# A change to a kernel

A Trainium2 kernel in raw Bass. Each change is traced through the code before it is run; then its result is given, and at the end why.

## The inputs

The reference program's inputs, by name, type and shape:

~~~text
x: float32 [16, 128, 256]
ctx_512: float32 [16, 128, 64]
L0_attn_conv_w: float32 [8192, 1, 4]
L0_attn_w_qkv: float32 [256, 8192]
L0_attn_w_z: float32 [256, 4096]
L0_attn_w_b: float32 [256, 32]
L0_attn_w_a: float32 [256, 32]
L0_attn_w_out: float32 [4096, 256]
L0_attn_dt_bias: float32 [32]
L0_attn_A_log: float32 [32]
L0_attn_norm_w: float32 [128]
L0_ffn_Wr: float32 [256, 7]
L0_ffn_br: float32 [7]
L0_ffn_gate_bias: float32 [7]
L0_ffn_Wup: float32 [7, 256, 256]
L0_ffn_bup: float32 [7, 256]
L0_ffn_Wgate: float32 [7, 256, 256]
L0_ffn_bgate: float32 [7, 256]
L0_ffn_Wdown: float32 [7, 256, 256]
L0_ffn_bdown: float32 [7, 256]
L0_ffn_Wsu: float32 [256, 256]
L0_ffn_bsu: float32 [256]
L0_ffn_Wsg: float32 [256, 256]
L0_ffn_bsg: float32 [256]
L0_ffn_Wsd: float32 [256, 256]
L0_ffn_bsd: float32 [256]
~~~

## The kernel

This version passes the check below. Parts that the changes do not touch are left out, as marked.

~~~python
import concourse.bass as bass
from concourse import mybir
from contextlib import ExitStack
B, S, H = 16, 128, 256
HV, HK = 32, 16
NSTEP = 4 * HK
LAG3, LAG4 = 8, 9
EARLY = 5
SLOTS = 9
RING = 12
NT = NSTEP + LAG4
NEG = -1.0e30
C_ONE, C_NW, C_M2, C_MQ, C_M1, C_PH, C_MH = 0, 1, 2, 3, 7, 9, 13
C_DG, C_NK, C_R2, C_SK, C_NQ, C_SS, C_RR, C_XS = 184, 24, 32, 144, 48, 96, 112, 128
# ... lines 15 to 58 left out
def decoder_layer(nc, x, ctx_kv, conv_w, w_qkv, w_z, w_b, w_a, w_out, dt_bias, a_log, norm_w,
# ... lines 60 to 67 left out
    with st:
# ... lines 69 to 76 left out
        def at(t, off, dims, p0=0, pn=128):
            w = width[t.name]
            return bass.AP(t, p0 * w + off, [[w, pn]] + [list(d) for d in dims])
# ... lines 80 to 82 left out
        def ps(i, off=0, dims=((1, 512),), p0=0, pn=128):
            return at(PS[i], off, dims, p0, pn)
        sem = {k: st.enter_context(nc.semaphore("s_" + k)) for k in SEMS}
# ... lines 86 to 92 left out
        Y = sb("Y", B, H)
# ... lines 94 to 96 left out
        U1 = sb("U1", 8, 32)
# ... lines 98 to 100 left out
        A1 = sb("A1", 2, 4, 128)
        A2 = sb("A2", 2, 4, 128)
        SQ = sb("SQ", 4, 2, 128)
        Q2 = sb("Q2", 4, 128)
# ... lines 105 to 111 left out
        CW = sb("CW", 64, 4)
        IDN = sb("IDN", 128)
        TRI = sb("TRI", 128)
        SM = sb("SM", 208)
# ... lines 116 to 129 left out
        one = at(SM, C_ONE, [[1, 1]])
# ... lines 131 to 149 left out
        with nc.Block() as block:
            @block.sync
            def _(sp):
# ... lines 153 to 163 left out
                def load_kq(hk):
                    if hk:
                        sp.wait_ge(sem["lo_kq"], hk)
                    for i, c in enumerate((HK * 128 + hk * 128, hk * 128)):
                        sp.dma_start(at(WR, W_KQ + i * 128, [[256, 2], [1, 128]]),
                                     w_qkv[:, c:c + 128].rearrange("(k p) n -> p k n", p=128)).then_inc(sem["ld_kq"], 16)
# ... lines 170 to 182 left out
                def load_wo(hk):
                    if hk >= 2:
                        sp.wait_ge(sem["out_mm"], 2 * (4 * (hk - 2) + 3) + 2)
# ... lines 186 to 238 left out
                load_kq(0)
# ... lines 240 to 249 left out
                for n in range(NT):
                    m, k = n - LAG3, n - LAG4
# ... lines 252 to 262 stand in the diff
                    if 0 <= vn < NSTEP:
                        load_ta(vn)
# ... lines 265 to 268 left out
                        load_rows(n + 2)
                    if 0 <= k < NSTEP and k % 4 == 3 and k // 4 + 2 < HK:
# ... lines 271 to 278 stand in the diff
                        sp.wait_ge(sem["kq_mm"], 2 * NSTEP)
                        sp.wait_ge(sem["bp"], 2 * NSTEP)
# ... lines 281 to 303 left out
            def _(pool):
# ... lines 305 to 313 left out
                def scale_wo(hk):
# ... lines 315 to 318 left out
                    pool.tensor_scalar(w, w, at(SM, C_NW, [[1, 1]]), 1.0, ALU.mult, ALU.mult).then_inc(sem["wo_scaled"], 1)
                def decay(n):
                    hk, g = divmod(n, 4)
                    o = (n % 2) * 1024
                    ap3 = at(EB, o, [[512, 2], [128, 4], [1, 128]])
                    pool.wait_ge(ld_rows[n % 2], 32 * (n // 2 + 1))
                    if n == 0:
                        pool.wait_ge(sem["sp"], 12)
                    pool.tensor_tensor(ap3, ap3, at(HJ, 4 * g * 32 + 2 * hk, [[1, 2], [32, 4], [0, 128]]),
                                       ALU.add).then_inc(sem["dec"], 1)
                    ap2 = at(EB, o, [[128, 8], [1, 128]])
                    pool.wait_ge(sem["dec"], 2 * n + 1)
                    pool.affine_select(out=ap2, in_=ap2, compare_op=ALU.is_ge, fill=NEG, base=0, pattern=[[0, 8], [1, 128]],
                                       channel_multiplier=-1).then_inc(sem["dec"], 1)
                def block_keys(b):
                    for hf in range(2):
# ... lines 335 to 340 left out
                        pool.tensor_tensor(at(KB, hf * 2048, [[128, 16], [1, 128]]),
                                           at(X, 512 + (b % 2) * 256 + hf * 128, [[0, 16], [1, 128]]),
                                           q(Q_MK, [[1, 16], [0, 128]]), ALU.mult).then_inc(sem["kb"], 1)
# ... lines 344 to 347 left out
                pool.memset(one, 1.0).then_inc(cst, 1)
                pool.memset(at(SM, C_M2, [[1, 1]]), 1.0).then_inc(cst, 1)
                select(at(SM, C_M2, [[1, 1]]), [[0, 1]], -64, 1, 0.0, ALU.is_ge, 7)
                pool.memset(at(SM, C_PH, [[1, 4]]), 0.5).then_inc(cst, 1)
                pool.memset(at(SM, C_MH, [[1, 8]]), -0.5).then_inc(cst, 1)
                pool.wait_ge(cst, 9)
# ... lines 354 to 359 stand in the diff
                    s1, s3, sv = n < NSTEP, 0 <= m < NSTEP, 0 <= vn < NSTEP
                    if n % 4 == 3 and n + 1 < NSTEP:
                        split_lo("kq", W_KQ, n // 4 + 1)
                    if s1:
# ... lines 364 to 368 left out
                        pool.tensor_tensor(at(Q2, 0, [[1, 512]]), qh, qh, ALU.mult).then_inc(sem["sq"], 1)
# ... lines 370 to 372 left out
                        pool.tensor_tensor(at(SM, C_SK + (n % 8) * 4, [[1, 4]]), at(SM, C_NK, [[1, 4]]),
                                           at(SM, C_PH, [[1, 4]]), ALU.pow).then_inc(sem["sk"], 1)
                    if sv and vn % 4 == 3 and vn + 1 < NSTEP:
# ... lines 376 to 386 stand in the diff
                        scale_wo(1)
                    if s3:
                        xs, rr, szp = at(SM, C_XS, [[1, 8]]), at(SM, C_RR, [[1, 8]]), at(SZ, (m % 2) * 1024, [[128, 8], [1, 128]])
                        xs2 = at(SM, C_XS, [[2, 4], [1, 2]])
                        pool.wait_ge(sem["ss"], m + 1)
                        pool.tensor_scalar(xs, at(SM, C_SS, [[1, 8]]), 1.0 / 128, 1.0, ALU.mult, ALU.mult).then_inc(sem["xs"], 1)
                        pool.wait_ge(sem["xs"], 2 * m + 1)
                        pool.wait_ge(sem["nq"], m + 1)
                        pool.tensor_tensor(xs2, xs2, at(SM, C_NQ + (m % RING) * 4, [[1, 4], [0, 2]]), ALU.add).then_inc(sem["xs"], 1)
                        pool.wait_ge(sem["xs"], 2 * m + 2)
                        pool.tensor_tensor(rr, xs, at(SM, C_MH, [[1, 8]]), ALU.pow).then_inc(sem["rr"], 1)
                        pool.wait_ge(sem["rr"], m + 1)
                        pool.tensor_tensor(szp, szp, at(SM, C_RR, [[1, 8], [0, 128]]), ALU.mult).then_inc(sem["on"], 1)
                    if NSTEP - 4 <= k < NSTEP:
                        g = k % 4
                        pool.wait_ge(sem["ln_v"], g + 1)
                        pool.tensor_tensor(q(Q_RS + 4 * g, [[1, 4]]), q(Q_RS + 4 * g, [[1, 4]]), at(SM, C_MH, [[1, 4]]),
                                           ALU.pow).then_inc(sem["ln_pow"], 1)
                    if m == NSTEP - 2:
# ... lines 406 to 408 left out
                        pool.wait_ge(sem["kq_mm"], 2 * NSTEP)
# ... lines 410 to 423 left out
                for kind, a, i in mixed_steps():
                    if kind == "n":
                        block_keys(a)
                    elif kind == "v" and i == 7:
                        pool.wait_ge(sem["ln0"], 4 * a + 3)
                        pool.tensor_tensor(q(Q_RS2, [[1, 1]]), q(Q_RS2, [[1, 1]]), at(SM, C_MH, [[1, 1]]),
                                           ALU.pow).then_inc(sem["pow0"], 1)
                    elif kind == "f":
                        for b in range(4 * a, 4 * a + 4):
                            rs = q(Q_RS2 + 50 + b % 4, [[1, 1]])
                            pool.wait_ge(sem["ln1"], 4 * b + 3)
                            pool.tensor_tensor(rs, rs, at(SM, C_MH, [[1, 1]]), ALU.pow).then_inc(sem["pow1"], 1)
            @block.scalar
            def _(act):
                def split_hi(name, off, j):
# ... lines 439 to 445 left out
                    act.activation(at(WH, off, [[1, 512]]), at(WR, off, [[1, 512]]), ACT.Copy).then_inc(sem["hi_" + name], 1)
                def kq_tap3(n):
# ... lines 448 to 453 stand in the diff
                        act.wait_ge(sem["kq_proj"], 2 * n + 1 + i)
                        act.activation(at(kq_buf(n), i * 512, [[1, 512]]), ps(i), ACT.Copy,
                                       scale=at(CW, tile * 4 + 3, [[1, 1]])).then_inc(sem["kq_tap3"], 1)
                def decay_exp(n):
                    act.wait_ge(sem["dec"], 2 * n + 2)
                    act.activation(at(EB, (n % 2) * 1024, full), at(EB, (n % 2) * 1024, full), ACT.Exp).then_inc(sem["dec_exp"], 1)
                def x1_T(b):
# ... lines 461 to 463 left out
                    if b == 0:
                        act.wait_ge(sem["inv"], INV_OPS * HK)
                    act.activation(at(X, (b % 2) * 256, [[1, 256]]), ps(4, 0, [[1, 256]]), ACT.Copy,
                                   scale=8.0 ** -0.5).then_inc(sem["x1_T"], 1)
                    if b >= 2:
                        act.wait_ge(sem["kb"], 2 * (b - 1))
                    act.activation(at(X, 512 + (b % 2) * 256, [[1, 256]]), ps(4, 256, [[1, 256]]), ACT.Copy).then_inc(sem["x1_T"], 1)
                for i in range(8):
                    act.wait_ge(sem["x_raw"], i + 1)
                    act.activation(at(XH, i * 512, [[1, 512]]), at(BP, i * 512, [[1, 512]]), ACT.Copy).then_inc(sem["x_hi"], 1)
# ... lines 474 to 479 left out
                act.activation(at(SZ, 1024, full), at(SZ, 1024, full), ACT.Exp, scale=-1.0).then_inc(sem["pre"], 1)
                act.activation(at(SM, C_AL, [[1, 32]]), at(SM, C_AL, [[1, 32]]), ACT.Exp).then_inc(sem["pre"], 1)
                act.wait_ge(sem["sp"], 1)
                act.activation(at(X, 0, full), at(TM, 0, full), ACT.Ln).then_inc(sem["pre"], 1)
                for n in range(NT):
                    m, k = n - LAG3, n - LAG4
                    vn = m + 1
                    s1, s3, s4, sv = n < NSTEP, 0 <= m < NSTEP, 0 <= k < NSTEP, 0 <= vn < NSTEP
                    if n % 4 == 3 and n + 1 < NSTEP:
                        split_hi("kq", W_KQ, n // 4 + 1)
                    if s3:
# ... lines 491 to 495 left out
                    if s1:
                        act.wait_ge(sem["kq_conv"], 6 * n + 6)
                        act.activation(at(kq_buf(n), 0, full), at(kq_buf(n), 0, full), ACT.Silu).then_inc(sem["kq_silu"], 1)
                        if n < EARLY:
                            kq_tap3(n + 1)
                    if s3:
                        act.wait_ge(sem["t64"], m + 1)
                        act.activation(at(TA, 0, [[64, 8], [1, 32]], 32, 32), ps(6, 256, [[1, 256]], 32, 32),
                                       ACT.Copy).then_inc(sem["t64_sb"], 1)
                    if sv:
                        if vn:
                            act.wait_ge(sem["v_tr"], 2 * vn)
                        for i in range(2):
                            act.wait_ge(sem["v_proj"], 2 * vn + 1 + i)
                            act.activation(at(A2, i * 512, [[1, 512]]), ps(i), ACT.Copy,
                                           scale=at(CW, (32 + 2 * (vn // 4) + i) * 4 + 3, [[1, 1]])).then_inc(sem["v_tap3"], 1)
                    if s3:
                        act.wait_ge(sem["u2"], m + 1)
                        act.activation(at(U2, 0, [[1, 512]], 64, 64), ps(7, 0, [[1, 512]], 64, 64), ACT.Copy,
                                       scale=-1.0).then_inc(sem["u2_sb"], 1)
# ... lines 516 to 527 stand in the diff
                        split_hi("z", W_Z, 0)
# ... lines 529 to 541 stand in the diff
                        for i in range(2):
                            act.wait_ge(sem["d_mm"], 2 * m + 1 + i)
                            act.activation(at(DL, i * 512, [[1, 512]]), ps(4 + i), ACT.Copy).then_inc(sem["delta"], 1)
# ... lines 545 to 547 left out
                    if EARLY <= n and n + 1 < NSTEP:
                        kq_tap3(n + 1)
                    if sv:
# ... lines 551 to 553 left out
                        for b in range(4):
                            act.wait_ge(sem["v_tr"], 2 * vn + 1 + b // 2)
                            act.activation(at(VV, b * 256, [[1, 256]]), ps(4 + b // 2, (b % 2) * 256, [[1, 256]]), ACT.Copy,
                                           scale=at(SM, C_SK + (vn % 8) * 4 + b, [[1, 1]])).then_inc(sem["vv"], 1)
                    if s3:
# ... lines 559 to 562 left out
                        for pr in pr8:
                            t = act.activation(at(DL, pr * 128, [[1, 128]]), at(SZ, (m % 2) * 1024 + pr * 128, [[1, 128]]),
                                               ACT.Square, accum_out=at(SM, C_SS + pr, [[1, 1]]))
                        t.then_inc(sem["ss"], 1)
                    if m == NSTEP - 1:
                        act.wait_ge(sem["ld_ctx"], 16)
                        act.wait_ge(sem["o_mm"], 2 * (NSTEP - 7) + 2)
                        for g in range(4):
                            act.activation(at(BP, 8 * g, [[32, 128], [1, 8]]), at(TI, 0, [[8, 128], [1, 8]]),
                                           ACT.Copy).then_inc(sem["ctx_rep"], 1)
                        x1_T(0)
                for kind, a, i in mixed_steps():
# ... lines 575 to 582 left out
                    elif kind == "w" and i % 2:
# ... lines 584 to 586 left out
                        act.activation(at(WT, i * 512, [[1, 512]]), ps(5 + i % 3), ACT.Copy).then_inc(sem["wt_act"], 1)
                    elif kind == "n":
                        x1_T(a)
                    elif kind == "r0":
                        for kt in range(2):
# ... lines 592 to 594 left out
                            act.activation(at(x2_buf(a), kt * 512, [[1, 512]]), ps(2 + kt), ACT.Copy).then_inc(sem["x2_T"], 1)
                    elif kind == "r2":
                        act.wait_ge(sem["route"], 22 * a + 19)
                        act.activation(q(Q_T, [[8, 4], [1, 7]]), q(Q_G, [[8, 4], [1, 7]]), ACT.Exp).then_inc(sem["route_exp"], 1)
                    elif kind == "r3":
# ... lines 600 to 602 left out
                        act.activation(at(U2, 0, [[1, 512]], 0, 8), ps(2, 0, [[1, 512]], 0, 8), ACT.Copy).then_inc(sem["p_T"], 1)
# ... lines 604 to 618 left out
            def _(dve):
                def tap(name, n, buf, tiles, s):
                    for i, tile in enumerate(tiles):
# ... lines 622 to 626 left out
                        dve.scalar_tensor_tensor(acc, ps(i, 0, [[128, 4], [1, 128 - s]]), at(CW, tile * 4 + 3 - s, [[1, 1]]), acc,
                                                 ALU.mult, ALU.add).then_inc(sem[name + "_conv"], 1)
                def kq_tap(n, s):
                    tap("kq", n, kq_buf(n), (HK + n // 4, n // 4), s)
# ... lines 631 to 633 left out
                def inverse(j):
                    dve.wait_ge(sem["ld_xb"], 16 * (j + 1))
                    if j:
# ... lines 637 to 643 stand in the diff
                        nb, blk = 16 // s, 66 * s
                        for it in range(min(nb, s)):
                            if nb <= s:
                                o, xo, to = it * s ** 3, it * blk + s, it * blk
                                dims = ([[s * s, s], [s, s], [1, s]], [[1, s], [0, s], [32, s]], [[0, s], [32, s], [1, s]])
                            else:
                                o, xo, to = it * s * s, s + it, 0
                                dims = ([[s ** 3, nb], [s, s], [1, s]], [[blk, nb], [0, s], [32, s]], [[blk, nb], [32, s], [1, s]])
# ... lines 652 to 663 stand in the diff
                                dims = ([[s * s, s], [s, s], [1, s]], [[1, s], [0, s], [32, s]], [[0, s], [1, s], [s, s]])
                            else:
                                o, xo, to = it * s * s, s * 33 + it, 0
                                dims = ([[s ** 3, nb], [s, s], [1, s]], [[blk, nb], [0, s], [32, s]], [[s * s, nb], [1, s], [s, s]])
# ... lines 668 to 691 stand in the diff
                        dve.tensor_tensor(at(TM, 0, [[16 * kn, 4], [kn, 16], [1, kn]]),
# ... lines 693 to 712 stand in the diff
                        dve.wait_ge(sem["kq_mm"], 2 * NSTEP)
                    for b in range(4 * g, 4 * g + 4):
                        t = dve.bn_stats(q(Q_ST + 6 * b, [[1, 6]]), y_row(b))
# ... lines 716 to 721 left out
                    dve.tensor_scalar(q(Q_RS + 4 * g, [[1, 4]]), q(Q_AG + 8 * g + 1, [[2, 4]]), 1e-5, None,
                                      ALU.add).then_inc(sem["ln_v"], 1)
                def apply_x1(g):
                    dve.wait_ge(sem["ln_pow"], g + 1)
                    for b in range(4 * g, 4 * g + 4):
                        dve.tensor_scalar(y_row(b), y_row(b), q(Q_AG + 2 * b, [[1, 1]]), q(Q_RS + b, [[1, 1]]),
                                          ALU.subtract, ALU.mult).then_inc(sem["x1"], 1)
                def norm_rows(b, stats, aggr, rs, ln, power):
# ... lines 730 to 733 left out
                    dve.tensor_scalar(q(rs, [[1, 1]]), q(aggr + 1, [[1, 1]]), 1e-5, None, ALU.add).then_inc(ln, 1)
                    dve.wait_ge(power, b + 1)
                    dve.tensor_scalar(y_row(b), y_row(b), q(aggr, [[1, 1]]), q(rs, [[1, 1]]), ALU.subtract,
                                      ALU.mult).then_inc(ln, 1)
# ... lines 738 to 750 left out
                for half in range(2):
                    dve.wait_ge(sem["ba_ps"], half + 1)
                    dve.tensor_scalar(at(SZ, half * 512, [[64, 8], [1, 32]]), ps(half, 0, [[64, 8], [1, 32]]), -1.0, None,
                                      ALU.mult).then_inc(sem["ab"], 1)
                    dve.tensor_tensor(at(SZ, half * 512 + 32, [[64, 8], [1, 32]]), ps(half, 32, [[64, 8], [1, 32]]),
                                      at(SM, C_DT, [[0, 8], [1, 32]]), ALU.add).then_inc(sem["ab"], 1)
# ... lines 757 to 759 left out
                dve.tensor_scalar(tm, az, 1.0, None, ALU.add).then_inc(spl, 1)
                dve.wait_ge(pre, 4)
                dve.tensor_scalar(tm, tm, -1.0, None, ALU.add).then_inc(spl, 1)
# ... lines 763 to 765 left out
                dve.tensor_tensor(tm, tm, tiny, ALU.add).then_inc(spl, 1)
                dve.tensor_tensor(lnx, lnx, tiny, ALU.add).then_inc(spl, 1)
# ... lines 768 to 770 left out
                dve.tensor_tensor(az, az, lnx, ALU.mult).then_inc(spl, 1)
                dve.wait_ge(spl, 7)
                dve.tensor_tensor(az, az, tm, ALU.mult).then_inc(spl, 1)
                dve.wait_ge(spl, 8)
                dve.scalar_tensor_tensor(at(SZ, 0, full), at(SZ, 0, full), 0.0, az, ALU.max, ALU.add).then_inc(spl, 1)
                dve.wait_ge(spl, 9)
                dve.scalar_tensor_tensor(at(TM, 0, [[32, 16], [1, 32]]), at(SZ, 32, [[64, 16], [1, 32]]), -1.0,
                                         at(SM, C_AL, [[0, 16], [1, 32]]), ALU.mult, ALU.mult).then_inc(spl, 1)
# ... lines 779 to 781 left out
                dve.scalar_tensor_tensor(at(HJ, 0, [[32, 16], [1, 32]]), at(TM, 512, [[32, 16], [1, 32]]), -1.0,
                                         at(SZ, 0, [[64, 16], [1, 32]]), ALU.mult, ALU.subtract).then_inc(spl, 1)
# ... lines 784 to 786 left out
                for n in range(NT):
                    m, k = n - LAG3, n - LAG4
# ... lines 789 to 835 stand in the diff
                                dve.wait_ge(sem["kq_mm"], 2 * n + 1 + b // 2)
                            dve.scalar_tensor_tensor(at(SQ, b * 256, [[1, 128]]), ps(2 + b // 2, (b % 2) * 256, [[1, 128]]), 1.0, idn,
                                                     ALU.mult, ALU.mult, accum_out=at(SM, C_DG + b, [[1, 1]])).then_inc(sem["dg"], 1)
# ... lines 839 to 841 left out
                        dve.tensor_scalar(at(SM, C_NK, [[1, 4]]), at(SM, C_DG, [[1, 4]]), 1e-6, None, ALU.add).then_inc(sem["nk"], 1)
                        dve.wait_ge(sem["nk"], n + 1)
                        if n:
                            dve.wait_ge(sem["kqs"], 4 * n)
                        dve.reciprocal(at(SM, C_R2, [[1, 4]]), at(SM, C_NK, [[1, 4]])).then_inc(sem["r2"], 1)
                    if s3:
                        dve.wait_ge(sem["tt128"], m + 1)
                        dve.tensor_copy(at(TTF, 64, [[128, 8], [1, 64]], 0, 64),
# ... lines 850 to 856 stand in the diff
                        if n >= SLOTS:
                            dve.wait_ge(sem["o_mm"], 2 * (n - SLOTS) + 2)
                        for v in range(2):
                            dve.tensor_tensor(slot(n, v * 256, [[512, 4], [128, 2], [1, 128]]),
# ... lines 861 to 876 stand in the diff
                            dve.wait_ge(sem["o_mm"], 2 * m + 1 + i)
# ... lines 878 to 885 stand in the diff
                        apply_x1(3)
                    if m == NSTEP - 1:
# ... lines 888 to 894 left out
                def top(f, c):
# ... lines 896 to 900 left out
                    dve.tensor_tensor(r(Q_T), r(Q_T), q(Q_W8, [[0, 4], [1, 7]]), ALU.mult).then_inc(rt, 1)
# ... lines 902 to 906 left out
                    dve.scalar_tensor_tensor(r(Q_BG), r(f), NEG, r(Q_BG), ALU.mult, ALU.add).then_inc(rt, 1)
                for kind, a, i in mixed_steps():
# ... lines 909 to 919 left out
                    elif kind == "v" and i == 7:
# ... lines 921 to 924 left out
                        dve.tensor_tensor(q(Q_XO, [[8, 32], [1, 8]]), ps(4, 0, [[9, 32], [1, 8]]), q(Q_RC, [[1, 32], [0, 8]]),
                                          ALU.mult).then_inc(att, 1)
                        dve.wait_ge(att, 3 * a + 2)
                        dve.tensor_tensor(y_row(a), y_row(a), q(Q_XO, [[1, 256]]), ALU.add).then_inc(att, 1)
                        dve.wait_ge(att, 3 * a + 3)
                        norm_rows(a, Q_ST2, Q_AG2, Q_RS2, sem["ln0"], sem["pow0"])
                    elif kind == "r1":
                        c = 22 * a
                        dve.wait_ge(sem["gate_mm"], a + 1)
                        dve.tensor_tensor(r(Q_G), ps(1, 0, [[8, 4], [1, 7]]), q(Q_BR, [[0, 4], [1, 7]]), ALU.add).then_inc(rt, 1)
                        dve.wait_ge(rt, c + 1)
                        dve.tensor_tensor(r(Q_BG), r(Q_G), q(Q_GB, [[0, 4], [1, 7]]), ALU.add).then_inc(rt, 1)
# ... lines 937 to 941 left out
                        dve.tensor_tensor(r(Q_F1), r(Q_F1), r(Q_F2), ALU.add).then_inc(rt, 1)
                        dve.wait_ge(rt, c + 15)
                        dve.tensor_scalar(r(Q_F1), r(Q_F1), -NEG, NEG, ALU.mult, ALU.add).then_inc(rt, 1)
                        dve.wait_ge(rt, c + 16)
                        dve.tensor_tensor(r(Q_G), r(Q_G), r(Q_F1), ALU.add).then_inc(rt, 1)
# ... lines 947 to 950 left out
                    elif kind == "r2":
                        c = 22 * a + 19
                        dve.wait_ge(sem["route_exp"], a + 1)
                        dve.tensor_reduce(q(Q_S, [[1, 4]]), r(Q_T), AX.X, ALU.add).then_inc(rt, 1)
# ... lines 955 to 957 left out
                        dve.tensor_tensor(r(Q_P + 32 * (a % 2)), r(Q_T), rb(Q_S), ALU.mult).then_inc(rt, 1)
                    elif kind == "r4":
                        for j in range(2):
                            yo = at(Y, (4 * a + 2 * j) * 256, [[1, 512]])
                            dve.wait_ge(sem["bias_mm"], 2 * a + j + 1)
                            dve.wait_ge(sem["x2_T"], 2 * a + 2)
                            dve.tensor_tensor(yo, yo, ps(2 + j), ALU.add).then_inc(sem["y_bias"], 1)
                    elif kind == "g":
                        s_ap = s_buf(a, i * 512, [[1, 512]])
                        dve.wait_ge(sem["g_silu"], 2 * a + i + 1)
                        dve.tensor_tensor(s_ap, s_ap, u_buf(a, i * 512, [[1, 512]]), ALU.mult).then_inc(sem["glu"], 1)
                    elif kind == "d":
# ... lines 970 to 974 left out
                        for b in range(2):
                            yo = y_row(4 * g + 2 * i + b)
                            if e8:
                                dve.wait_ge(sem["y_exp"], 4 * (a - 1) + 2 * i + b + 1)
                            dve.scalar_tensor_tensor(yo, ps(i, b * 256, [[1, 256]]),
                                                     q(Q_P + 32 * (g % 2) + 8 * (2 * i + b) + e8, [[1, 1]]), yo, ALU.mult,
                                                     ALU.add).then_inc(sem["y_exp"], 1)
# ... lines 982 to 986 left out
            def _(pe):
# ... lines 988 to 997 left out
                def kq_proj(n):
# ... lines 999 to 1003 left out
                    for i in range(2):
# ... lines 1005 to 1009 left out
                            pe.wait_ge(sem["ab"], 2 * i + 2)
                            pe.wait_ge(sem["x_lo"], 8)
# ... lines 1012 to 1019 stand in the diff
                    if b >= 2:
                        pe.wait_ge(sem["att"], 3 * (b - 2) + 2)
# ... lines 1022 to 1025 left out
                    for kt in range(2):
                        pe.transpose(ps(4, kt * 128, [[1, 128]]), at(Y, b * 256 + kt * 128, [[1, 128]]), idn)
# ... lines 1028 to 1034 left out
                for kt in range(2):
                    for g in range(4):
                        for b in range(4):
                            t = pe.transpose(ps(kt * 4 + g, b * 128, [[1, 128]]), at(Y, (4 * g + b) * H + kt * 128, [[1, 128]]), idn)
# ... lines 1039 to 1056 left out
                for n in range(NT):
                    m, k = n - LAG3, n - LAG4
                    vn = m + 1
                    s1, s3, s4, sv = n < NSTEP, 0 <= m < NSTEP, 0 <= k < NSTEP, 0 <= vn < NSTEP
                    if s3:
                        hk, g = divmod(m, 4)
                        pe.wait_ge(sem["ld_ta"], 48 * (m + 1))
# ... lines 1064 to 1071 stand in the diff
                                              at(TA, pr * 64, [[1, 32]], r0, 32), start=True, stop=True)
                        t.then_inc(sem["u1"], 1)
                        if g == 0:
                            pe.wait_ge(sem["lo_z"], hk + 1)
                        for i in range(2):
                            pe.wait_ge(sem["vv"], 4 * m + 2 + 2 * i)
                            for b in range(2):
                                for kt in range(2):
                                    xo, w = kt * 2048 + (4 * g + 2 * i + b) * 128, W_Z + kt * 256
                                    t = three(ps(4 + i, b * 256, [[1, 256]]), at(XH, xo, [[1, 128]]), at(XL, xo, [[1, 128]]),
# ... lines 1082 to 1091 stand in the diff
                    if s3:
                        pe.wait_ge(sem["ld_tt"], 64 * (m + 1))
                        pe.wait_ge(sem["u1_sb"], 2 * m + 2)
                        for pr in pr8:
# ... lines 1096 to 1103 stand in the diff
                                t = pe.matmul(ps(6 + i, pr * 32, [[1, 32]], 64 * i, 32), at(U1, pr * 32, [[1, 32]], r0, 32),
                                              at(TTF, pr * 128 + r0, [[1, 32]], r0, 32), start=True, stop=True)
                        t.then_inc(sem["tt64"], 1)
                    if sv:
                        if vn % 4 == 0:
                            pe.wait_ge(sem["lo_v"], vn // 4 + 1)
                        for i in range(2):
                            if s1:
# ... lines 1112 to 1115 left out
                    if s3:
# ... lines 1117 to 1122 left out
                    if s1:
                        buf = kq_buf(n)
                        pe.wait_ge(sem["kq_silu"], n + 1)
# ... lines 1126 to 1131 stand in the diff
                                t.then_inc(sem["kq_mm"], 1)
                    if s3:
                        pe.wait_ge(sem["u2_sb"], m + 1)
# ... lines 1135 to 1138 left out
                    if s4:
                        pe.wait_ge(sem["on"], k + 1)
                        for i in range(2):
                            if s3:
# ... lines 1143 to 1152 left out
                        for i in range(2):
                            pe.wait_ge(sem["on_T"], 2 * k + 1 + i)
                            if s3 and i == 0:
                                pe.wait_ge(sem["u2_sb"], m + 1)
                            elif s3:
# ... lines 1158 to 1164 left out
                            t.then_inc(sem["out_mm"], 1)
                    if s3:
                        pe.wait_ge(sem["tt128_sb"], m + 1)
                        for i in range(2):
                            if s4:
# ... lines 1170 to 1178 left out
                    if n >= EARLY:
                        kq_proj(n + 1)
                    if s3:
                        pe.wait_ge(sem["delta"], 2 * m + 2)
                        for i in range(2):
                            if s4:
                                pe.wait_ge(sem["y_add"], 2 * k + 2 - i)
# ... lines 1186 to 1192 left out
                    if sv:
                        pe.wait_ge(sem["v_silu"], vn + 1)
                        for b in range(4):
                            if b % 2 == 0 and s3:
# ... lines 1197 to 1203 left out
                        pe.wait_ge(sem["kqs"], 4 * NSTEP)
# ... lines 1205 to 1209 left out
                        2: (sem["kqs"], 4 * NSTEP - 2), 3: (sem["bias_T"], 1)}
# ... lines 1211 to 1222 left out
                            pe.wait_ge(sem["y_add"], 2 * NSTEP)
# ... lines 1224 to 1334 left out
~~~

## The check

Each version is built for the chip and then run in the instruction-level simulator with its race detector on. The run must end, and the outputs must be finite and agree with the reference within bounds. A version can fail by a data race, a semaphore race, a deadlock, NaN or inf, wrong values, a read of memory that it has not written, or a refusal by the build. The simulator fills memory that was never written with NaN and refuses most reads of bytes that still belong to an earlier tile. The race detector takes semaphore waits and drains, with what follows from them, as order. Queue order serves between TensorE's matmuls and transposes, except in the row-tile case below; on another engine it does not order a compute instruction's write after an earlier compute instruction's read, whatever the distance. It also counts as data races, when nothing orders them, two engines on one PSUM bank and 32-partition quadrant, reads included; two matmuls from different row tiles of one tiling mode into one bank and quadrant; and two Pool instructions in which different Q7 cores both read or both write the same 16 partitions, the cores being counted from each operand's start partition. A wait on an engine's compute instruction covers its earlier compute instructions. Most reads of SBUF or PSUM bytes last written under another tensor's name are refused, padding included.

## Change 1, to the kernel above

~~~diff
--- before.py
+++ after.py
@@ -252,11 +252,11 @@
                     vn = m + 1
                     if n % 4 == 0 and 4 <= n <= NSTEP:
                         load_x(n // 4 - 1)
-                    if 0 <= m < NSTEP and m % 4 == 3 and m // 4 + 1 < HK:
+                    if 0 <= m < NSTEP and m % 4 == 1 and m // 4 + 1 < HK:
                         load_z(m // 4 + 1)
-                    if n < EARLY and (n + 1) % 4 == 3:
-                        load_kq((n + 1) // 4 + 1)
-                    if 0 <= vn < NSTEP and vn % 4 == 3 and vn // 4 + 1 < HK:
+                    if n % 4 == 1 and n // 4 + 1 < HK:
+                        load_kq(n // 4 + 1)
+                    if 0 <= vn < NSTEP and vn % 4 == 1 and vn // 4 + 1 < HK:
                         load_v(vn // 4 + 1)
                     if 0 <= vn < NSTEP and vn % 4 == 0:
                         store_t(vn // 4)
@@ -271,8 +271,6 @@
                         load_wo(k // 4 + 2)
                     if k == 0:
                         load_wo(1)
-                    if EARLY <= n and n + 1 < NSTEP and (n + 1) % 4 == 3 and n + 2 < NSTEP:
-                        load_kq((n + 1) // 4 + 1)
                     if m == NSTEP - 2:
                         sp.wait_ge(sem["st_t"], 16 * HK)
                         sp.wait_ge(sem["st_tn"], 16 * HK)
@@ -354,6 +352,8 @@
                 split_lo("kq", W_KQ, 0)
                 split_lo("v", W_V, 0)
                 scale_wo(0)
+                decay(0)
+                decay(1)
                 for n in range(NT):
                     m, k = n - LAG3, n - LAG4
                     vn = m + 1
@@ -376,11 +376,10 @@
                         split_lo("v", W_V, vn // 4 + 1)
                     if n == 0:
                         split_lo("z", W_Z, 0)
-                        decay(0)
                     if s3 and m % 4 == 3 and m + 1 < NSTEP:
                         split_lo("z", W_Z, m // 4 + 1)
-                    if n + 1 < NSTEP:
-                        decay(n + 1)
+                    if n + 2 < NSTEP:
+                        decay(n + 2)
                     if 0 <= k < NSTEP and k % 4 == 3 and k // 4 + 2 < HK:
                         scale_wo(k // 4 + 2)
                     if k == 0:
@@ -448,6 +447,7 @@
                     back = n - 2 if n < 6 else n - 1
                     if back >= 0:
                         act.wait_ge(sem["kq_mm"], 2 * back + 2)
+                        act.wait_ge(sem["sq"], back + 1)
                     if n == 0:
                         act.wait_ge(sem["ld_small"], 96)
                     for i, tile in enumerate((HK + n // 4, n // 4)):
@@ -516,12 +516,6 @@
                     if sv and vn % 4 == 0:
                         act.wait_ge(sem["inv"], INV_OPS * (vn // 4 + 1))
                         act.activation(at(TM, 0, [[1, 32], [32, 32]]), at(TI, 0, [[32, 32], [1, 32]]), ACT.Copy).then_inc(sem["tn"], 1)
-                    if s1:
-                        act.wait_ge(sem["r2"], n + 1)
-                        for b in range(4):
-                            act.wait_ge(sem["kq_mm"], 2 * n + 1 + b // 2)
-                            act.activation(at(SQ, b * 256, [[1, 256]]), ps(2 + b // 2, (b % 2) * 256, [[1, 256]]), ACT.Copy,
-                                           scale=at(SM, C_R2 + b, [[1, 1]])).then_inc(sem["kqs"], 1)
                     if sv and vn % 4 == 3 and vn + 1 < NSTEP:
                         split_hi("v", W_V, vn // 4 + 1)
                     if n == 0:
@@ -529,13 +523,19 @@
                         decay_exp(0)
                     if s3 and m % 4 == 3 and m + 1 < NSTEP:
                         split_hi("z", W_Z, m // 4 + 1)
+                    if n + 1 < NSTEP:
+                        decay_exp(n + 1)
                     if s4:
                         for i in range(2):
                             act.wait_ge(sem["on_tr"], 2 * k + 1 + i)
                             act.wait_ge(sem["o_mm"], 2 * k + 2)
                             act.activation(at(DL, i * 512, [[1, 512]]), ps(4 + i), ACT.Copy).then_inc(sem["on_T"], 1)
-                    if n + 1 < NSTEP:
-                        decay_exp(n + 1)
+                    if s1:
+                        act.wait_ge(sem["r2"], n + 1)
+                        for b in range(4):
+                            act.wait_ge(sem["kq_mm"], 2 * n + 1 + b // 2)
+                            act.activation(at(SQ, b * 256, [[1, 256]]), ps(2 + b // 2, (b % 2) * 256, [[1, 256]]), ACT.Copy,
+                                           scale=at(SM, C_R2 + b, [[1, 1]])).then_inc(sem["kqs"], 1)
                     if s3:
                         if s4:
                             act.wait_ge(sem["out_mm"], 2 * k + 2)
@@ -637,7 +637,7 @@
                         dve.wait_ge(sem["st_t"], 16 * j)
                     dve.tensor_scalar(at(TI, 1, [[66, 16]]), at(X, 1, [[66, 16]]), -1.0, None, ALU.mult).then_inc(inv, 1)
                     done = INV_OPS * j + 1
-                    yield
+                    yield 100
                     if j:
                         dve.wait_ge(sem["st_tn"], 16 * j)
                     for s in (2, 4, 8):
@@ -652,12 +652,12 @@
                             dve.wait_ge(inv, done)
                             dve.tensor_tensor(at(TM, o, dims[0]), at(X, xo, dims[1]), at(TI, to, dims[2]), ALU.mult).then_inc(inv, 1)
                             done += 1
-                            yield
+                            yield 100 + nb * s * s * s // min(nb, s)
                         dve.wait_ge(inv, done)
                         dve.tensor_reduce(at(UT, 0, [[1, nb * s * s]]), at(TM, 0, [[s, nb * s * s], [1, s]]), AX.X, ALU.add,
                                           negate=False).then_inc(inv, 1)
                         done += 1
-                        yield
+                        yield 100 + nb * s * s * s
                         for it in range(min(nb, s)):
                             if nb <= s:
                                 o, xo, to = it * s ** 3, it * blk + s * 33, it * s * s
@@ -668,24 +668,24 @@
                             dve.wait_ge(inv, done)
                             dve.tensor_tensor(at(TM, o, dims[0]), at(TI, xo, dims[1]), at(UT, to, dims[2]), ALU.mult).then_inc(inv, 1)
                             done += 1
-                            yield
+                            yield 100 + nb * s * s * s // min(nb, s)
                         dve.wait_ge(inv, done)
                         dve.tensor_reduce(at(TI, s, [[blk, nb], [1, s], [32, s]]), at(TM, 0, [[s, nb * s * s], [1, s]]),
                                           AX.X, ALU.add, negate=True).then_inc(inv, 1)
                         done += 1
-                        yield
+                        yield 100 + nb * s * s * s
                     for q4 in range(4):
                         k0, kn = 4 * q4, 16 - 4 * q4
                         dve.wait_ge(inv, done)
                         dve.tensor_tensor(at(TM, 0, [[16 * kn, 4], [kn, 16], [1, kn]]), at(X, k0 * 32 + 16, [[0, 4], [1, 16], [32, kn]]),
                                           at(TI, k0 * 32 + k0, [[32, 4], [0, 16], [1, kn]]), ALU.mult).then_inc(inv, 1)
                         done += 1
-                        yield
+                        yield 100 + 64 * kn
                         dve.wait_ge(inv, done)
                         dve.tensor_reduce(at(UT, k0, [[1, 4], [16, 16]]), at(TM, 0, [[kn, 64], [1, kn]]), AX.X,
                                           ALU.add).then_inc(inv, 1)
                         done += 1
-                        yield
+                        yield 100 + 64 * kn
                     for q4 in range(4):
                         i0, kn = 4 * q4, 4 * q4 + 4
                         dve.wait_ge(inv, done)
@@ -693,20 +693,22 @@
                                           at(TI, 16 * 32 + 16 + i0, [[1, 4], [0, 16], [32, kn]]),
                                           at(UT, 0, [[0, 4], [1, 16], [16, kn]]), ALU.mult).then_inc(inv, 1)
                         done += 1
-                        yield
+                        yield 100 + 64 * kn
                         dve.wait_ge(inv, done)
                         dve.tensor_reduce(at(TI, 16 + i0, [[1, 4], [32, 16]]), at(TM, 0, [[kn, 64], [1, kn]]), AX.X,
                                           ALU.add, negate=True).then_inc(inv, 1)
                         done += 1
-                        yield
+                        yield 100 + 64 * kn
                 under_way = []
-                def pump(count):
-                    while count and under_way:
-                        said = next(under_way[0], "over")
-                        if said == "over":
+                spare = 0.0
+                def pump(room):
+                    nonlocal spare
+                    spare = min(spare, 0.0) + room * rate
+                    while spare > 0 and under_way:
+                        cost = next(under_way[0], 0)
+                        if cost == 0:
                             under_way.pop(0)
-                        else:
-                            count -= 1
+                        spare -= cost
                 def norm_x1(g):
                     dve.wait_ge(sem["y_add"], 2 * (NSTEP - 4 + g) + 2)
                     if g == 0:
@@ -789,47 +791,41 @@
                     vn = m + 1
                     s1, s3, s4, sv = n < NSTEP, 0 <= m < NSTEP, 0 <= k < NSTEP, 0 <= vn < NSTEP
                     rate = 1 if s1 else 2
+                    if s3:
+                        dve.wait_ge(sem["u1"], m + 1)
+                        for i in range(2):
+                            dve.tensor_scalar(at(U1, 0, [[1, 256]], 32 + 64 * i, 32), ps(6 + i, 0, [[1, 256]], 32 + 64 * i, 32),
+                                              -1.0, None, ALU.mult).then_inc(sem["u1_sb"], 1)
                     if s1 and (n > EARLY or n == 0):
                         kq_tap(n, 2)
-                        pump(rate)
-                    if s3:
-                        dve.wait_ge(sem["u1"], m + 1)
-                        for i in range(2):
-                            dve.tensor_scalar(at(U1, 0, [[1, 256]], 32 + 64 * i, 32), ps(6 + i, 0, [[1, 256]], 32 + 64 * i, 32),
-                                              -1.0, None, ALU.mult).then_inc(sem["u1_sb"], 1)
                     if s1:
                         if n > EARLY or n == 0:
                             kq_tap(n, 3)
-                            pump(rate)
                         if n < EARLY:
                             for s in (1, 2, 3):
                                 kq_tap(n + 1, s)
-                                pump(rate)
                     if 1 <= n <= NSTEP:
                         dve.wait_ge(sem["nq_mm"], n)
-                        dve.tensor_scalar(at(SM, C_NQ + ((n - 1) % RING) * 4, [[1, 4]]), ps(7, 256, [[1, 4]]), 1e-6, 128e-6, ALU.add,
+                        dve.tensor_scalar(at(SM, C_NQ + ((n - 1) % RING) * 4, [[1, 4]]), ps(3, 0, [[1, 4]]), 1e-6, 128e-6, ALU.add,
                                           ALU.mult).then_inc(sem["nq"], 1)
-                    pump(3 * rate)
+                    pump(2500)
                     if s3:
                         dve.wait_ge(sem["tt64"], m + 1)
                         for i in range(2):
                             dve.tensor_copy(at(TTF, 32 + 64 * i, [[128, 8], [1, 32]], 64 * i, 32),
                                             ps(6 + i, 0, [[32, 8], [1, 32]], 64 * i, 32)).then_inc(sem["tt64_sb"], 1)
                     if n % 4 == 3:
-                        pump(1000)
+                        pump(50000)
                     if n % 4 == 0 and 4 <= n <= NSTEP:
                         under_way.append(inverse(n // 4 - 1))
-                    pump(rate)
+                    pump(800)
                     if s3:
                         if k > NSTEP - 4:
                             apply_x1(k % 4 - 1)
                     if sv:
                         v_tap(vn, 1)
-                        pump(rate)
                     if sv:
                         v_tap(vn, 2)
-                        pump(rate)
-                    pump(rate)
                     if s1:
                         for b in range(4):
                             if b % 2 == 0:
@@ -850,7 +846,16 @@
                                         ps(6, 0, [[64, 8], [1, 64]], 0, 64)).then_inc(sem["tt128_sb"], 1)
                     if sv:
                         v_tap(vn, 3)
-                        pump(rate)
+                        pump(500)
+                    if k == NSTEP - 1:
+                        apply_x1(2)
+                    if s4:
+                        for i in range(2):
+                            yo = at(Y, (4 * (k % 4) + 2 * i) * 256, [[1, 512]])
+                            dve.wait_ge(sem["out_mm"], 2 * k + 1 + i)
+                            if k >= 4:
+                                dve.wait_ge(sem["y_add"], 2 * (k - 4) + 1 + i)
+                            dve.tensor_tensor(yo, yo, ps(7 - i), ALU.add).then_inc(sem["y_add"], 1)
                     if s1:
                         dve.wait_ge(sem["kqs"], 4 * n + 4)
                         dve.wait_ge(sem["dec_exp"], n + 1)
@@ -861,16 +866,7 @@
                                               at(SQ, 0, [[256, 4], [128, 2], [1, 128]]),
                                               at(EB, (n % 2) * 1024 + v * 512, [[128, 4], [0, 2], [1, 128]]),
                                               ALU.mult).then_inc(sem["bp"], 1)
-                    if k == NSTEP - 1:
-                        apply_x1(2)
-                    if s4:
-                        for i in range(2):
-                            yo = at(Y, (4 * (k % 4) + 2 * i) * 256, [[1, 512]])
-                            dve.wait_ge(sem["out_mm"], 2 * k + 1 + i)
-                            if k >= 4:
-                                dve.wait_ge(sem["y_add"], 2 * (k - 4) + 1 + i)
-                            dve.tensor_tensor(yo, yo, ps(7 - i), ALU.add).then_inc(sem["y_add"], 1)
-                            pump(2 * rate)
+                    pump(1500)
                     if s3:
                         dve.wait_ge(sem["z_silu"], 2 * m + 2)
                         for i in range(2):
@@ -878,8 +874,6 @@
                             dve.tensor_tensor(z_half(m, i), z_half(m, i), ps(6 + i), ALU.mult).then_inc(sem["og"], 1)
                     if EARLY <= n and n + 1 < NSTEP:
                         kq_tap(n + 1, 1)
-                        pump(rate)
-                    pump(2 * rate)
                     if NSTEP - 4 <= k < NSTEP:
                         norm_x1(k % 4)
                     if k == NSTEP - 1:
@@ -1012,8 +1006,9 @@
                         proj(i, W_KQ + 128 * i, n % 4).then_inc(sem["kq_proj"], 1)
                 def q_norms(n):
                     pe.wait_ge(sem["sq"], n + 1)
+                    pe.wait_ge(sem["kqs"], 4 * n + 4)
                     for b in range(4):
-                        t = pe.matmul(ps(7, 256 + b, [[1, 1]]), at(Q2, b * 128, [[1, 128]]), one, start=True, stop=True)
+                        t = pe.matmul(ps(3, b, [[1, 1]]), at(Q2, b * 128, [[1, 128]]), one, start=True, stop=True)
                     t.then_inc(sem["nq_mm"], 1)
                 def x1_tr(b):
                     pe.wait_ge(sem["x1"], b + 1)
@@ -1064,8 +1059,6 @@
                         for i in range(2):
                             if m:
                                 pe.wait_ge(sem["og"], 2 * m - 1 + i)
-                            else:
-                                pe.wait_ge(sem["nq"], n - 1)
                             r0 = 64 * i
                             for pr in pr8:
                                 t = pe.matmul(ps(6 + i, pr * 32, [[1, 32]], r0 + 32, 32), slot(m, pr * 256 + r0 + 32, [[1, 32]], r0, 32),
@@ -1082,10 +1075,8 @@
                                               at(WH, w, [[1, 256]]), at(WL, w, [[1, 256]]), kt)
                             t.then_inc(sem["z_mm"], 1)
                             if i == 0 and n <= NSTEP:
-                                pe.wait_ge(sem["u1_sb"], 2 * m + 2)
                                 q_norms(n - 1)
                     elif 1 <= n <= NSTEP:
-                        pe.wait_ge(sem["nq"], n - 1)
                         q_norms(n - 1)
                     if n < EARLY:
                         kq_proj(n + 1)
@@ -1096,8 +1087,6 @@
                             t = pe.matmul(ps(6, 256 + pr * 32, [[1, 32]], 32, 32), at(TTF, pr * 128 + 32, [[1, 32]], 32, 32),
                                           at(U1, pr * 32, [[1, 32]], 32, 32), start=True, stop=True)
                         t.then_inc(sem["t64"], 1)
-                        if n <= NSTEP:
-                            pe.wait_ge(sem["nq"], n)
                         for i in range(2):
                             r0 = 32 + 64 * i
                             for pr in pr8:
@@ -1126,6 +1115,8 @@
                         for b in range(4):
                             if n and b % 2 == 0:
                                 pe.wait_ge(sem["kqs"], 4 * (n - 1) + 2 + b)
+                            if n and b == 2:
+                                pe.wait_ge(sem["nq"], n)
                             t = pe.matmul(ps(2 + b // 2, (b % 2) * 256, [[1, 256]]), at(buf, b * 128, [[1, 128]]),
                                           at(buf, b * 128, [[512, 2], [1, 128]]), start=True, stop=True)
                             if b % 2:
~~~

### Trace

1. Hunks in order.
- SP: `load_z`, `load_kq` and `load_v` move to residue 1 (regions of WR; `lo_*`, `ld_*`).
- Pool: `decay(0)` and `decay(1)` run before the loop, then `decay(n + 2)` (EB halves, `dec`, `ld_rows`).
- ACT: `kq_tap3` gains `sq >= back + 1`. The `kqs` copies (banks 2 and 3 to SQ) move behind `on_T`, and `decay_exp(n + 1)` moves ahead of it.
- DVE: `inverse` yields costs and `pump` takes a budget. `u1_sb` moves up, `nq` reads bank 3, and `bp` moves behind `y_add`.
- PE: `q_norms` writes bank 3 columns 0 to 3 and waits on `kqs`. Waits on `nq` before `u1`, before `q_norms` and before `tt64` go, as does `u1_sb` before `q_norms`. `kq_mm` gains `nq >= n` at b == 2.

2. SP loads. Can `load_kq(hk)` overwrite WR too early, or block? It waits `lo_kq >= hk`.
- At n=1, hk=1, met by the initial split. At n=5, hk=2, met by `split_lo` at Pool n=3. The last is n=57, hk=15; n=61 fails `n // 4 + 1 < HK`.
- All 15 later blocks load once, before the split at n%4==3.
- `load_z` starts at m=1 (n=9), long after the z split at n=0. `load_v(1)` comes at vn=1 (n=8), and vn=3 consumes it. Their bodies are left out.

3. Pool decay. Before the loop it needs `sp >= 12`, from DVE's prelude, and rows 0 and 1. The old n=0 iteration also consumed both rows, and only `load_rows(n + 2)` is in the SP loop, so rows 0 and 1 come from outside it. Counts: `decay(0)` ends at `dec` 2 and `decay(1)` at 4. `decay(n)` waits `dec >= 2n+1`, which is right in issue order. The last is n=61, giving decay(63).

4. Does `decay(n + 2)` close a cycle? Its DMA reuses the EB half of row n, so it must follow `bp(n)` (the wait line is left out). `bp(n)` needs `kqs(n)`, `dec_exp(n)` and, in the new order, `out_mm(k)`.
- `out_mm(k)` needs `on(k)`, which Pool made in iteration n-1.
- `dec_exp(n)` came at ACT n-1.
- `kqs(n)` sits behind `on_T(k)` and behind `decay_exp(n+1)`, which needs Pool's decay(n+1) from iteration n-1.
- Pool's tail of iteration n (`ss`, `on(m)`) feeds later `on_tr`. Pool's `sk(n)` stands ahead of the decay. No cycle.

5. `kq_tap3`. For n=6, back=5 and `sq >= 6`; this also guards A2 before the first v use at ACT n=7. For n+1=10, issued in ACT iteration 9, back=9 and `sq >= 10` needs `kq_silu(9)`, given earlier in that ACT iteration. Pool's iteration 8 needs only `ss(0)` and `bp(8)`. The wait is met.

6. Bank 3, write side. `q_norms(n-1)` waits `kqs >= 4(n-1)+4`, so ACT has finished reading bank 3. ACT's copy waited `r2 >= n`, which follows DVE's `dg` reads of step n-1. `start=True` clears the written bits of the whole bank in the quadrants touched, but every product in banks 2 and 3 in this loop is a single start/stop matmul, so no partial sum is lost. The z sum just ahead of it is in bank 4 and closed.

7. Bank 3, read side. DVE waits `nq_mm >= n`; PE's next bank 3 write is `kq_mm(n)` at b=2, after `pe.wait_ge(sem["nq"], n)`. In DVE iteration n, `nq` stands before `dg(n)`; the `u1`, the `nq_mm` and the projections of the taps that it needs or stands behind are all issued earlier by PE. At n=4, taps of step 5 need `kq_proj(5)`, which precedes `kq_mm(4)` on PE, and `kq_tap3(5)` needs `kq_mm(3)` and `sq(3)`. No circle.

8. After the last step: `q_norms(63)` runs at n=64 and DVE reads it at n=64. Could a tail user of bank 3 race it? PE waits `tt128_sb` for m=56 in iteration 64, a DVE instruction after that `nq` read. Later PE writes are ordered. The block that waits `kqs >= 4 * NSTEP` has its condition left out; nothing printed places it earlier.

9. Removed PE waits.
- `nq` before `u1` at m=0: did it also order `slot(0)` after `bp(0)`? No `bp` wait stands there. PE iteration 7 now waits `nq >= 7`, a DVE instruction issued after bp(0..6), so slot 0 is covered. For m>=1 `og` covers it.
- Before `tt64`, `u1_sb >= 2m+2` remains, which guards the bank 6 and 7 reads.
- The old `u1_sb` before `q_norms` protected bank 7 only.

10. DVE moves. SQ: `dg(n+1)` writes what `bp(n)` reads on the same engine, and queue order does not cover this. For n+1>=6 the taps (n+1, 1..3) follow `bp(n)`, each accumulating on the last; the wait in `tap` is left out, but their place relative to `bp` is unchanged. For n+1<=4 the taps of iteration n+1 do the same. For n+1=5 there are no taps. The inverse must serve: n=4 `pump(800)` spends 100+132+132+164+132+132+164=956, leaving -156; after `bp(4)`, `pump(1500)` has 1344 and issues several 164-cost operations, each after `dve.wait_ge(inv, done)`. An operation past `bp(4)` is waited for, so the gap is closed.

11. ACT's `kqs(n+1)` write to SQ waits `r2`, issued after `bp(n)`. DL: `on_T` follows `on_tr` and `o_mm >= 2k+2`; delta still follows `out_mm`. `bp(n)` writes its slot after `o_mm >= 2(n-9)+2`.

12. Pump budget. Total cost is 100+856+2024+4696+5920+5920=19516, under 50000 at n%4==3. So inverse(0) ends at n=7, before ACT's `inv` wait for vn=0; inverse(15) starts at n=64 and ends at n=67. A finished generator gives 0 and is popped. `rate` is set before every call, and `spare` is nonlocal to the enclosing function. The instruction count and INV_OPS stay.

13. `y_add(k)` before `bp(n)`: `out_mm(k)` needs `on_T(k)`, whose PE transpose follows `kq_mm(n)`; none needs `bp(n)`. `u1_sb(m)` at the top needs `u1(m)`, which needs `og(m-1)` and a TA load from SP iteration n-1. Both come earlier.

14. Weighing: the riskiest new access is the `q_norms` write to bank 3, closed by `kqs >= 4n+4` before it and `nq >= n` after it. The SQ reuse at n=5 is next, closed by the inverse waits. The remainder is unseen lines. The forecast is a pass.

Verdict before the run: it passes the check (chance of passing: 81 in 100).

### Result

The version passed the check.

## Why change 1 passed

A near version failed with a data race:

~~~text
RaceCondition: Single-core race (core 0)
WRITE(A1) without proper synchronization with prior op READ(A1) which is Pool instruction #48, but this WRITE is only synchronized with Pool instructions through #47.
Prior Instruction I-1709 :  PL TensorTensor wait:S[s_nq_mm]>=6 out=[dt.float32@Q2_set:[[512, 128], [1, 512]]] in=[dt.float32@A1_set+512:[[1024, 128], [1, 512]], dt.float32@A1_set+512:[[1024, 128], [1, 512]]] op=AluOpType.mult  update:S[s_sq]++1
[cut]
~~~

From that version to this one:

~~~diff
--- before.py
+++ after.py
@@ -448,4 +448,5 @@
                     if back >= 0:
                         act.wait_ge(sem["kq_mm"], 2 * back + 2)
+                        act.wait_ge(sem["sq"], back + 1)
                     if n == 0:
                         act.wait_ge(sem["ld_small"], 96)
@@ -798,5 +799,4 @@
                     if s1 and (n > EARLY or n == 0):
                         kq_tap(n, 2)
-                        pump(500)
                     if s1:
                         if n > EARLY or n == 0:
@@ -809,5 +809,5 @@
                         dve.tensor_scalar(at(SM, C_NQ + ((n - 1) % RING) * 4, [[1, 4]]), ps(3, 0, [[1, 4]]), 1e-6, 128e-6, ALU.add,
                                           ALU.mult).then_inc(sem["nq"], 1)
-                    pump(2000)
+                    pump(2500)
                     if s3:
                         dve.wait_ge(sem["tt64"], m + 1)
@@ -847,4 +847,5 @@
                     if sv:
                         v_tap(vn, 3)
+                        pump(500)
                     if k == NSTEP - 1:
                         apply_x1(2)
~~~

The change could most easily have broken at the reuse of A1. Pool's `sq` instruction squares `qh` out of the kq buffer, and ACT's `kq_tap3` later overwrites that buffer. In the old order `decay(n + 1)` stood after `sq(n)` on Pool. ACT's `act.wait_ge(sem["dec"], 2 * n + 2)` in `decay_exp(n + 1)`, which from n = EARLY on stands ahead of `kq_tap3(n + 1)`, therefore also covered the `sq(n)` read.

Now Pool issues `decay(n + 1)` in iteration n-1, before `sq(n)`, so the same `dec` wait covers one step less. `act.wait_ge(sem["sq"], back + 1)` supplies the lost order directly. The `kq_mm` wait shows only that PE has read the buffer.

The near version lacks that line. Its message names the Pool read I-1709, which waits `s_nq_mm` >= 6 and increments `s_sq`, against a write of A1 ordered only through Pool #47. The read is likely `sq(6)` and the write likely `kq_tap3(7)` in ACT iteration 6, since the writer is cut. There back is 6, so the new wait asks for `sq` >= 7. The deciding rule is the check's: a write on another engine needs a wait that covers the earlier read. The Trainium skill's architecture page likewise says that engines synchronize only through semaphores.

On a chip. No chip run of this version is shown, and a pass in the simulator leaves that open.

The trace in hindsight. The forecast was right. Step 5 met the deciding wait but tested it mainly for a block. Neither it nor step 4 noted that moving `decay` took the cover of `sq(n)` away from `dec`, so the main reason is missing.
False: step 5, "needs only `ss(0)` and `bp(8)`"; Pool iteration 8 also waits `nq` >= 1. Step 12, "ends at n=67"; at rate 2 the budgets reach 5600 after n=64, 16200 after n=65 and 21200 at the first pump of n=66, above 19516, so inverse(15) ends at n=66.
Steps 2, 4, 8 and 10 rested partly on left-out lines. The pass settles their doubts and bank 3 for the simulator.

To carry over. When a producer is hoisted on its queue, list the earlier instructions that waits on its semaphore used to cover, and find a new wait for each buffer reuse among them.
